# A change to a kernel

A Trainium2 kernel in Tile. Each change is traced through the code before it is run; then its result is given, and at the end why.

## The kernel

This version passes the check below.

~~~python
import math
from contextlib import ExitStack
import concourse.bass as bass
import concourse.tile as tile
from concourse import mybir
from concourse.masks import make_identity
from concourse._compat import with_exitstack
F32 = mybir.dt.float32
AF = mybir.ActivationFunctionType
ALU = mybir.AluOpType
AX = mybir.AxisListType
P = 128
EPS = 1e-5
def in_program_order(tc):
    last = {}
    for i in tc.nc.cur_bb.bb.instructions:
        if i.engine in last:
            tc.add_manual_dep(
                i,
                last[i.engine],
                mybir.DependencyInfo(mybir.DependencyClass.NoSync, mybir.DependencyReason.DATA),
                reason="program order",
            )
        last[i.engine] = i.name
@with_exitstack
def tile_xattn(
    ctx: ExitStack,
    tc: tile.TileContext,
    x: bass.AP,
    ctx_768: bass.AP,
    w_text: bass.AP,
    b_text: bass.AP,
    w_audio: bass.AP,
    b_audio: bass.AP,
    w_out: bass.AP,
    b_out: bass.AP,
    g1: bass.AP,
    beta1: bass.AP,
    g2: bass.AP,
    beta2: bass.AP,
    g_out: bass.AP,
    beta_out: bass.AP,
    out: bass.AP,
):
    nc = tc.nc
    B, L, D = x.shape
    S, DA = ctx_768.shape[1:]
    H = w_text.shape[1]
    ND, NA, NH = D // P, DA // P, H // P
    T = 4
    NG = L // (T * P)
    scale = 1.0 / math.sqrt(H)
    const = ctx.enter_context(tc.tile_pool(name="const", bufs=1))
    prep = ctx.enter_context(tc.tile_pool(name="prep", bufs=1))
    batch = ctx.enter_context(tc.tile_pool(name="batch", bufs=1))
    xio = ctx.enter_context(tc.tile_pool(name="xio", bufs=5))
    xqs = ctx.enter_context(tc.tile_pool(name="xqs", bufs=2))
    scrap = ctx.enter_context(tc.tile_pool(name="scrap", bufs=1))
    soft = ctx.enter_context(tc.tile_pool(name="soft", bufs=4))
    work = ctx.enter_context(tc.tile_pool(name="work", bufs=3))
    zs = ctx.enter_context(tc.tile_pool(name="zs", bufs=13))
    small = ctx.enter_context(tc.tile_pool(name="small", bufs=10))
    ps1 = ctx.enter_context(tc.tile_pool(name="ps1", bufs=1, space=bass.MemoryType.PSUM))
    ps2 = ctx.enter_context(tc.tile_pool(name="ps2", bufs=2, space=bass.MemoryType.PSUM))
    def bank(tag, name):
        return (ps2 if tag == "h" else ps1).tile([P, 4, P], F32, tag=tag, name=name)
    R = 32
    Q = P // R
    S1 = S + 1
    Y0 = P - S1
    YD = P
    def ypair(name):
        return ps2.tile([P, 8 * P], F32, tag="y", name=name)
    def load(name, shape, src):
        t = const.tile(shape, F32, name=name)
        nc.sync.dma_start(out=t, in_=src)
        return t
    cad = ctx_768.rearrange("b s d -> (b s) d")
    ca = {0: [load("ca0", [S, DA], cad[:S])]}
    wc = xqs.tile([P, ND, T, P], F32, tag="xq", name="wc").rearrange("p k t c -> p k (t c)")
    wcd = w_text.rearrange("(k p) h -> p k h", p=P)
    nc.sync.dma_start(out=wc[:, :2], in_=wcd[:, :2])
    nc.sync.dma_start(out=wc[:, 2:], in_=wcd[:, 2:])
    wa = load("wa", [P, NA, H], w_audio.rearrange("(k p) h -> p k h", p=P))
    ba = load("ba", [P, H], b_audio.partition_broadcast(P))
    vec_rows = const.tile([3 * NH, P], F32, name="vec_rows")
    for i, v in enumerate((g1, g2, beta2)):
        nc.sync.dma_start(
            out=vec_rows[i * NH : (i + 1) * NH, :], in_=v.rearrange("(j p) -> j p", p=P)
        )
    bc = load("bc", [P, H], b_text.partition_broadcast(P))
    groups = [(b, g) for b in range(B) for g in range(NG)]
    xs, xq = {}, {}
    def load_x(i):
        if i < len(groups):
            b, g = groups[i]
            t = xio.tile([P, T, D], F32, tag="x", name=f"x_{i}")
            nc.sync.dma_start(
                out=t,
                in_=x[b, g * T * P : (g + 1) * T * P, :].rearrange("(t p) d -> p t d", p=P),
            )
            xs[i] = t
    def spread_x(i):
        if i < len(groups):
            t = xqs.tile([P, Q, T, P], F32, tag="xq", name=f"xq_{i}")
            for a in range(Q):
                src = xs[i][a * R : (a + 1) * R].rearrange("j t (k q i) -> j q (t k) i", q=Q, i=R)
                for q in range(Q):
                    nc.sync.dma_start(
                        out=t[q * R : (q + 1) * R, a].rearrange("j t (k i) -> j (t k) i", i=R),
                        in_=src[:, q],
                    )
            xq[i] = t
    load_x(0)
    be1 = load("be1", [P, H], beta1.partition_broadcast(P))
    wo = load("wo", [P, NH, H], w_out.rearrange("(k p) h -> p k h", p=P))
    bo = load("bo", [P, H], b_out.partition_broadcast(P))
    spread_x(0)
    load_x(1)
    ca[1] = [
        load(f"ca{r}", [min(P, B * S - r), DA], cad[r : min(r + P, B * S)]) for r in range(S, B * S, P)
    ]
    go = load("go", [P, H], g_out.partition_broadcast(P))
    beo = load("beo", [P, H], beta_out.partition_broadcast(P))
    spread_x(1)
    ident = const.tile([P, P], F32, name="ident")
    make_identity(nc, ident)
    mhalf = const.tile([P, T], F32, name="mhalf")
    nc.gpsimd.memset(mhalf, -0.5)
    warm = const.tile([P, T], F32, name="warm")
    nc.scalar.activation(warm, mhalf, AF.Exp)
    pw = [ypair(f"wct_ps_{i}") for i in range(2)]
    def keep_warm(n):
        for i in range(n):
            nc.tensor.transpose(pw[1][:, (i % 4) * P : (i % 4 + 1) * P], ident, ident)
    def rsqrt(dst, v):
        nc.gpsimd.tensor_tensor(dst, v, mhalf[: v.shape[0], : v.shape[1]], ALU.pow)
    wct = const.tile([P, NH, D], F32, name="wct")
    bct = const.tile([P, NH, P], F32, name="bct")
    be1t = const.tile([P, NH, P], F32, name="be1t")
    vec = const.tile([P, 3 * NH], F32, name="vec")
    mu = [const.tile([P, ND, S1 + D], F32, name=f"mu_{i}") for i in range(2)]
    made, later = {}, {}
    def flat(t):
        return t.rearrange("p k q -> p (k q)")
    def prepare(batches, last_columns):
        b0, nb = batches[0], len(batches)
        in_slots = not last_columns
        N = nb * S
        N1 = N + last_columns
        blocks = [slice(r, min(r + P, N)) for r in range(0, N, P)]
        va, kn, mvs, krs = [], [], [], []
        def keyed_tile(name, chunks, n):
            t = prep.tile([P, chunks * (B - 1) * S], F32, name=f"{name}_{b0}", tag=name)
            return t[:, : chunks * n].rearrange("p (k n) -> p k n", n=n)
        cat = keyed_tile("cat", NA, N)
        vat = keyed_tile("vat", NH, N)
        kt = keyed_tile("kt", NH, N)
        kg = keyed_tile("kg", NH, N1)
        def turned_rows(rows, src, tag):
            n = rows.stop - rows.start
            pt = bank("prep" if in_slots or tag == "vat" else "et", f"{tag}_ps_{b0}_{rows.start}")
            for k in range(src.shape[1] // P):
                nc.tensor.transpose(
                    pt[:, k, :n], src[:n, k * P : (k + 1) * P], ident[:n, :n]
                )
            return pt[:, : src.shape[1] // P, :n]
        def product(rows, keys, weights, tag, m):
            n = rows.stop - rows.start
            pv = flat(bank("prep" if in_slots else "h", f"{tag}_ps_{b0}_{rows.start}"))
            for k in range(m):
                nc.tensor.matmul(
                    pv[:n, :],
                    lhsT=keys[:, k, rows],
                    rhs=weights[:, k, :],
                    start=(k == 0),
                    stop=(k == m - 1),
                )
            return pv[:n, :]
        for i, rows in enumerate(blocks):
            pt = turned_rows(rows, ca[b0][i], "cat")
            yield
            nc.scalar.copy(cat[:, :, rows], pt)
        yield
        def statistics(i, pv):
            n = pv.shape[0]
            va.append(prep.tile([P, H], F32, name=f"va_{b0}_{i}", tag=f"va{i}"))
            nc.vector.tensor_tensor(va[i][:n], pv, ba[:n], ALU.add)
            st = prep.tile([P, 6], F32, name=f"kst_{b0}_{i}", tag=f"kst{i}")
            nc.vector.bn_stats(st[:n], va[i][:n])
            mvs.append(prep.tile([P, 2], F32, name=f"kmv_{b0}_{i}", tag=f"kmv{i}"))
            nc.vector.bn_aggr(mvs[i][:n], st[:n])
            krs.append(prep.tile([P, 1], F32, name=f"kr_{b0}_{i}", tag=f"kr{i}"))
            nc.vector.tensor_scalar_add(krs[i][:n], mvs[i][:n, 1:2], EPS)
            rsqrt(krs[i][:n], krs[i][:n])
        def normed(i, n):
            kn.append(prep.tile([P, H], F32, name=f"kn_{b0}_{i}", tag=f"kn{i}"))
            nc.vector.tensor_scalar(
                kn[i][:n], va[i][:n], mvs[i][:n, 0:1], krs[i][:n], ALU.subtract, ALU.mult
            )
        for i, rows in enumerate(blocks):
            pv = product(rows, cat, wa, "va", NA)
            yield
            if i:
                normed(i - 1, P)
            statistics(i, pv)
        yield
        normed(len(blocks) - 1, pv.shape[0])
        for i, rows in enumerate(blocks):
            pt = turned_rows(rows, va[i], "vat")
            yield
            nc.scalar.copy(vat[:, :, rows], pt)
            pt = turned_rows(rows, kn[i], "kt")
            yield
            if last_columns:
                nc.vector.tensor_copy(kg[:, :, N:N1], bct[:, :, 0:1])
            for j in range(NH):
                nc.scalar.activation(
                    kt[:, j, rows],
                    pt[:, j, :],
                    AF.Identity,
                    scale=vec[:, NH + j : NH + j + 1],
                    bias=vec[:, 2 * NH + j : 2 * NH + j + 1],
                )
                nc.vector.tensor_scalar(
                    kg[:, j, rows], kt[:, j, rows], vec[:, j : j + 1], None, ALU.mult
                )
        yield
        per = min(ND, 4 * P // N1)
        for k0 in range(0, ND, per):
            pm = flat(bank("prep" if in_slots else "h", f"m_ps_{b0}_{k0}"))
            for k in range(k0, min(k0 + per, ND)):
                c = (k - k0) * N1
                for j in range(NH):
                    nc.tensor.matmul(
                        pm[:, c : c + N1],
                        lhsT=wct[:, j, k * P : (k + 1) * P],
                        rhs=kg[:, j, :],
                        start=(j == 0),
                        stop=(j == NH - 1),
                    )
            yield
            ks = slice(k0, min(k0 + per, ND))
            pm = pm[:, : per * N1].rearrange("p (k n) -> p k n", n=N1)
            for i, b in enumerate(batches):
                if b > 1:
                    later[b] = later.get(b) or batch.tile([P, ND, S], F32, name=f"m_{b}", tag=f"m{b}")
                m = later[b] if b > 1 else mu[b][:, :, :S]
                nc.scalar.copy(m[:, ks, :], pm[:, :, i * S : (i + 1) * S])
            if last_columns:
                nc.scalar.mul(mu[b0][:, ks, S:S1], pm[:, :, N:N1], 2.0)
        uws = [batch.tile([P, 2, S1], F32, name=f"uw_{b}", tag=f"uw{b}") for b in batches]
        vws = [batch.tile([P, H], F32, name=f"vw_{b0}_{i}", tag=f"vw{b0}_{i}") for i in range(len(blocks))]
        pu = flat(bank("prep", f"uw_ps_{b0}"))
        for i, (rows, keys, n) in enumerate(((bct, kg, N1), (be1t, kt, N))):
            for j in range(NH):
                nc.tensor.matmul(
                    pu[:, i * N1 : i * N1 + n],
                    lhsT=rows[:, j, :],
                    rhs=keys[:, j, :],
                    start=(j == 0),
                    stop=(j == NH - 1),
                )
        if nb == 1:
            by_batch = [vws[0][:S]]
        else:
            by_batch = [vws[0][:S]] + [
                batch.tile([S, H], F32, name=f"vw_{b}", tag=f"vwb{b}") for b in batches[1:]
            ]
        for b, uw, vw in zip(batches, uws, by_batch):
            made[b] = mu[b % 2], uw, vw
        yield
        for i, uw in enumerate(uws):
            for v in range(2):
                nc.vector.tensor_copy(uw[:, v, :S], pu[:, v * N1 + i * S : v * N1 + (i + 1) * S])
        if last_columns:
            nc.vector.tensor_scalar_add(uws[0][:, 0, S:], pu[:, N:N1], H * EPS)
        else:
            for uw in uws:
                nc.vector.tensor_copy(uw[:, 0, S:], made[0][1][:, 0, S:])
        for i, rows in enumerate(blocks):
            pv = product(rows, vat, wo, "vw", NH)
            yield
            nc.vector.tensor_tensor(vws[i][: pv.shape[0]], pv, bo[: pv.shape[0]], ALU.add)
        if nb > 1:
            for i, vw in list(enumerate(by_batch))[1:]:
                lo, hi = i * S, (i + 1) * S
                for r, rows in enumerate(blocks):
                    a, z = max(lo, rows.start), min(hi, rows.stop)
                    if a < z:
                        nc.sync.dma_start(
                            out=vw[a - lo : z - lo], in_=vws[r][a - rows.start : z - rows.start]
                        )
    NT = len(groups) * T
    turned = {}
    def turn(n):
        i, t = divmod(n, T)
        if n < NT:
            xt = work.tile([P, ND, P], F32, name=f"xt_{n}", tag="xt")
            nc.vector.transpose(
                xt.rearrange("p k (a j) -> p a k j", j=R),
                xq[i][:, :, t].rearrange("p a (k i) -> p a k i", i=R),
            )
            turned[n] = xt
    END = NT - 12
    CATCH_UP = (56, 58, 60, 62)
    NORMS = [1, 1, 1, 2] * 3
    batches, start = [], 0
    for size in [T] * (END // T) + [2] * 4 + [1] * 4:
        batches.append(range(start, start + size))
        start += size
    batch_of = {n: tiles for tiles in batches for n in tiles}
    def by_vector(n):
        return n % T == T - 1 or n >= NT - 2
    def applies(n):
        return 2 if n >= NT or n in CATCH_UP else 1
    def norms(n):
        if n < END:
            return bool(to_norm) and to_norm[0] % T == n % T
        return NORMS[n - END] if n - END < len(NORMS) else 2
    ys, state, kept = {}, {}, []
    class Batch:
        def __init__(self, tiles):
            f, self.tiles, self.m = tiles[0], tiles, len(tiles)
            self.uw, self.vw = made[groups[f // T][0]][1:]
            self.w = kept[0][:, groups[f // T][0], :S] if kept else self.uw[:, 1, :S]
            self.e = soft.tile([P, T, S1], F32, name=f"e_{f}", tag="e")
            def columns(name):
                return small.tile([P, T], F32, name=f"{name}_{f}", tag=name)
            self.ss, self.rs, self.mx, self.inv = map(columns, ("ss", "rs", "mx", "inv"))
            self.sz, self.sq, self.ro, self.nm = map(columns, ("sz", "sq", "ro", "nm"))
            self.z = {}
    def of(n):
        tiles = batch_of[n]
        f = tiles[0]
        if f not in state:
            state[f] = Batch(tiles)
        return state[f], slice(n - f, n - f + 1)
    def project(n, due):
        mub = made[groups[n // T][0]][0]
        xt = turned.pop(n)
        y = ypair(f"y_{n}")
        for k in reversed(range(ND)):
            w = S1 + min(k + 1, ND - 1) * P
            nc.tensor.matmul(
                y[:, Y0 : Y0 + w],
                lhsT=xt[:, k, :],
                rhs=mub[:, k, :w],
                start=(k == ND - 1),
                stop=(k == 0),
            )
            if k == ND - 1:
                nc.tensor.matmul(
                    y[:, Y0 + w : Y0 + w + P],
                    lhsT=xt[:, k, :],
                    rhs=mub[:, k, w : w + P],
                    start=True,
                    stop=True,
                )
                for s in due:
                    turn_weights(s, 0, s.m)
        ys[n] = y
    def score(n):
        i, t = divmod(n, T)
        y = ys.pop(n)
        s, c = of(n)
        e = s.e[:, n - s.tiles[0], :]
        nc.vector.tensor_tensor(e, y[:, Y0:YD], s.uw[:, 0, :], ALU.add)
        junk = scrap.tile([P, D], F32, name=f"junk_{n}", tag="junk")
        nc.vector.tensor_tensor_reduce(
            out=junk,
            in0=y[:, YD : YD + D],
            in1=xs[i][:, t, :],
            scale=1.0,
            scalar=e[:, S:S1],
            op0=ALU.mult,
            op1=ALU.add,
            accum_out=s.ss[:, c],
        )
    def row_scale(s):
        rs = s.rs[:, : s.m]
        nc.gpsimd.tensor_scalar(rs, s.ss[:, : s.m], H * EPS, None, ALU.max)
        rsqrt(rs, rs)
    def scale_scores(s):
        for q in range(s.m):
            e = s.e[:, q, :S]
            nc.vector.scalar_tensor_tensor(
                e, e, s.rs[:, q : q + 1], s.w, ALU.mult, ALU.add
            )
        nc.vector.tensor_reduce(s.mx[:, : s.m], s.e[:, : s.m, :S], AX.X, ALU.max, negate=True)
    def exponential(s):
        for q in range(s.m):
            c = slice(q, q + 1)
            e = s.e[:, q, :S]
            nc.scalar.activation(e, e, AF.Exp, bias=s.mx[:, c], accum_out=s.inv[:, c])
    def turn_weights(s, a, z):
        f = s.tiles[0]
        if a == 0:
            s.et = soft.tile([S, T, P], F32, name=f"et_{f}", tag="et")
        pe = bank("et", f"et_ps_{f}_{a}")
        for q in range(a, z):
            nc.tensor.transpose(pe[:S, q, :], s.e[:, q, :S], ident)
        nc.scalar.copy(s.et[:, a:z, :], pe[:S, a:z, :])
    def apply(n):
        s, c = of(n)
        s.h = getattr(s, "h", {})
        s.h[n] = flat(bank("h", f"h_{n}"))
        nc.tensor.matmul(
            s.h[n], lhsT=s.et[:, n - s.tiles[0], :], rhs=s.vw, start=True, stop=True
        )
    def residual(n):
        i, t = divmod(n, T)
        s, c = of(n)
        if n == s.tiles[0]:
            nc.vector.reciprocal(s.inv[:, : s.m], s.inv[:, : s.m])
        z = s.z[n] = zs.tile([P, H], F32, name=f"z_{n}", tag="z")
        nc.vector.scalar_tensor_tensor(
            z, s.h.pop(n), s.inv[:, c], xs[i][:, t, :], ALU.mult, ALU.add, accum_out=s.sz[:, c]
        )
    def squares(n):
        s, c = of(n)
        junk = scrap.tile([P, H], F32, name=f"sqj_{n}", tag="sqj")
        nc.scalar.activation(
            junk, s.z[n], AF.Square, bias=s.sz[:, c], scale=-float(H), accum_out=s.sq[:, c]
        )
    def deviations(n):
        s, c = of(n)
        m = s.m
        nc.scalar.mul(s.nm[:, :m], s.sz[:, :m], -1.0 / H)
        nc.gpsimd.tensor_scalar(
            s.ro[:, :m], s.sq[:, :m], float(H) ** -3, EPS, ALU.mult, ALU.add
        )
        rsqrt(s.ro[:, :m], s.ro[:, :m])
    def store(n):
        rows = out.rearrange("b l d -> (b l) d")
        nc.sync.dma_start(out=rows[n * P : (n + 1) * P, :], in_=of(n)[0].z[n])
    def norm_on_vector(n):
        s, c = of(n)
        z = s.z[n]
        nc.vector.scalar_tensor_tensor(z, z, s.nm[:, c], go, ALU.add, ALU.mult)
        nc.vector.scalar_tensor_tensor(z, z, s.ro[:, c], beo, ALU.mult, ALU.add)
        store(n)
    def norm_shift(s):
        f = s.tiles[0]
        s.no = small.tile([P, T], F32, name=f"no_{f}", tag="no")
        nc.vector.tensor_tensor(s.no[:, : s.m], s.nm[:, : s.m], s.ro[:, : s.m], ALU.mult)
    def norm_elsewhere(n):
        s, c = of(n)
        z = s.z[n]
        if not hasattr(s, "no"):
            norm_shift(s)
        nc.scalar.activation(z, z, AF.Identity, bias=s.no[:, c], scale=s.ro[:, c])
        yield
        nc.gpsimd.tensor_tensor(z, z, go, ALU.mult)
        nc.gpsimd.tensor_tensor(z, z, beo, ALU.add)
        store(n)
        yield
    steps = prepare([0], 1)
    keep_warm(12)
    next(steps)
    keep_warm(24)
    next(steps)
    next(steps)
    nmean = const.tile([P, ND], F32, name="nmean")
    for k in range(ND):
        nc.vector.tensor_reduce(nmean[:, k : k + 1], wc[:, k, :], AX.X, ALU.add)
        nc.vector.tensor_scalar_mul(nmean[:, k : k + 1], nmean[:, k : k + 1], -1.0 / H)
        if k % 2:
            nc.scalar.activation(
                wc[:, k, :], wc[:, k, :], AF.Identity, bias=nmean[:, k : k + 1], scale=1.0
            )
        else:
            nc.vector.tensor_scalar(wc[:, k, :], wc[:, k, :], nmean[:, k : k + 1], None, ALU.add)
    for j in range(NH):
        pt = pw[j % 2][:, (j // 2) * D : (j // 2 + 1) * D]
        for k in range(ND):
            nc.tensor.transpose(
                pt[:, k * P : (k + 1) * P], wc[:, k, j * P : (j + 1) * P], ident
            )
        if j == 1:
            next(steps)
        (nc.vector.tensor_copy if j % 2 else nc.scalar.copy)(wct[:, j, :], pt)
    pt = bank("h", "vec_ps")
    nc.tensor.transpose(pt[:, 0, : 3 * NH], vec_rows, ident[: 3 * NH, : 3 * NH])
    nc.vector.tensor_copy(vec, pt[:, 0, : 3 * NH])
    bmean = const.tile([P, 1], F32, name="bmean")
    nc.vector.tensor_reduce(bmean, bc, AX.X, ALU.add)
    nc.vector.tensor_scalar_mul(bmean, bmean, 1.0 / H)
    nc.vector.tensor_scalar(bc, bc, bmean, None, ALU.subtract)
    next(steps)
    pg = [ypair(f"g_ps_{i}") for i in range(2)]
    def gram(k):
        n = (k + 1) * P
        p = pg[k % 2][:, (k // 2) * D : (k // 2) * D + n]
        for j in range(NH):
            nc.tensor.matmul(
                p,
                lhsT=wct[:, j, k * P : (k + 1) * P],
                rhs=wct[:, j, :n],
                start=(j == 0),
                stop=(j == NH - 1),
            )
        u = mu[0][:, k, S1 : S1 + n]
        if k:
            nc.scalar.mul(u[:, : n - P], p[:, : n - P], 2.0)
        nc.vector.tensor_copy(u[:, n - P :], p[:, n - P :])
        nc.gpsimd.tensor_copy(mu[1][:, k, S1 : S1 + n], u)
    for k in range(ND - 1):
        gram(k)
    next(steps)
    for src, dst, f in ((bc, bct, 1.0), (be1, be1t, scale)):
        pt = bank("h", "rows_ps")
        for j in range(NH):
            nc.tensor.transpose(pt[:, j, :], src[:, j * P : (j + 1) * P], ident)
        nc.scalar.mul(dst, pt, f)
    next(steps)
    gram(ND - 1)
    turn(0)
    turn(1)
    next(steps)
    next(steps)
    at = {tiles[-1]: tiles for tiles in batches}
    to_apply, applied, to_norm, on_vector = [], [], [], []
    W_KEPT = 20
    def keep_w():
        kept.append(bank("prep", "w_ps"))
        for b in range(B):
            nc.scalar.copy(kept[0][:, b, :S], made[b][1][:, 1, :S])
    def ended(n, short):
        tiles = at.get(n, ())
        return [state[tiles[0]]] if tiles and (len(tiles) < T) == short else []
    n = 0
    while n < NT or applied or to_apply or to_norm or on_vector or n < NT + 3:
        i, t = divmod(n, T)
        if n < NT:
            b, g = groups[i]
            if t == 0:
                load_x(i + 2)
            if t == 2:
                spread_x(i + 2)
            if n == 2:
                steps = prepare(list(range(1, B)), 0)
                nc.gpsimd.tensor_copy(mu[1][:, :, S:S1], mu[0][:, :, S:S1])
            if t == 1 and g == 1 and b + 1 in later:
                nc.gpsimd.tensor_copy(mu[(b + 1) % 2][:, :, :S], later[b + 1])
        if n < NT:
            project(n, ended(n - 2, True))
        else:
            for s in ended(n - 2, True):
                turn_weights(s, 0, s.m)
        for s in ended(n - 2, True):
            to_apply += s.tiles
        if 0 < n <= NT:
            score(n - 1)
        ready = to_norm[: norms(n)]
        del to_norm[: len(ready)]
        elsewhere = [q for q in ready if not by_vector(q)]
        on_vector += [q for q in ready if by_vector(q)]
        elsewhere = [norm_elsewhere(q) for q in elsewhere]
        for p in elsewhere:
            next(p)
        scored = ended(n - 1, True) + ended(n - 1, False)
        for s in scored:
            row_scale(s)
        for p in elsewhere:
            next(p)
        if n == W_KEPT:
            keep_w()
        else:
            next(steps, None)
        turn(n + 2)
        for q in applied:
            residual(q)
        for s in scored:
            scale_scores(s)
        past, applied = applied, to_apply[: applies(n)]
        del to_apply[: len(applied)]
        for q in applied:
            apply(q)
        for s in ended(n - 2, False):
            turn_weights(s, 0, T // 2)
            to_apply += s.tiles[: T // 2]
        for s in ended(n - 3, False):
            turn_weights(s, T // 2, T)
            to_apply += s.tiles[T // 2 :]
        for q in past:
            squares(q)
        for s in scored:
            exponential(s)
        for q in past:
            if q == batch_of[q][-1]:
                deviations(q)
                to_norm.extend(batch_of[q])
        for q in on_vector[: 1 if n < NT else 2]:
            norm_on_vector(q)
            on_vector.remove(q)
        n += 1
    in_program_order(tc)
_INS = ["x", "ctx_768"] + [
    "L0_xattn_" + n
    for n in (
        "W_text", "b_text", "W_audio", "b_audio", "W_out", "b_out",
        "g1", "beta1", "g2", "beta2", "g_out", "beta_out",
    )
]
_OUTS = [((4, 2048, 512), "float32")]
def kernel(**inputs):
    import numpy as _np
    import concourse.bacc as _bacc
    import concourse.tile as _tile
    from concourse import mybir as _mybir
    from concourse.bass_utils import run_bass_kernel_spmd as _run
    nc = _bacc.Bacc("TRN2", target_bir_lowering=False, num_devices=1)
    arrays, args = {}, []
    for name in _INS:
        a = _np.ascontiguousarray(inputs[name])
        arrays[f"in_{name}_dram"] = a
        args.append(nc.dram_tensor(f"in_{name}_dram", a.shape, _mybir.dt.from_np(a.dtype), kind="ExternalInput").ap())
    for i, (shape, dtype) in enumerate(_OUTS):
        dt = _mybir.dt.from_np(_np.dtype(dtype))
        args.append(nc.dram_tensor(f"out_{i}_dram", shape, dt, kind="ExternalOutput").ap())
    with _tile.TileContext(nc) as tc:
        tile_xattn(tc, *args)
    r = _run(nc, [arrays], core_ids=[0])
    got = tuple(r.results[0][f"out_{i}_dram"] for i in range(len(_OUTS)))
    return got[0]
~~~

## The check

Each version is built for the chip and then run in the instruction-level simulator with its race detector on. The run must end, and the outputs must be finite and agree with the reference within bounds. A version can fail by a data race, a semaphore race, a deadlock, NaN or inf, wrong values, a read of memory that it has not written, or a refusal by the build. The simulator fills memory that was never written with NaN and refuses most reads of bytes that still belong to an earlier tile. Tile gives a tile its slot at its first write; tiles of one tag take their slots in the order in which the code first writes them, while other ready work may be reordered; a deadlock over slots is found when the kernel is built. The race detector takes semaphore waits and drains, with what follows from them, as order. Queue order serves between TensorE's matmuls and transposes, except in the row-tile case below; on another engine it does not order a compute instruction's write after an earlier compute instruction's read, whatever the distance. It also counts as data races, when nothing orders them, two engines on one PSUM bank and 32-partition quadrant, reads included; two matmuls from different row tiles of one tiling mode into one bank and quadrant; and two Pool instructions in which different Q7 cores both read or both write the same 16 partitions, the cores being counted from each operand's start partition. A wait on an engine's compute instruction covers its earlier compute instructions. Most reads of SBUF or PSUM bytes last written under another tensor's name are refused, padding included.

## Change 1, to the kernel above

~~~diff
--- before.py
+++ after.py
@@ -59,7 +59,7 @@
     soft = ctx.enter_context(tc.tile_pool(name="soft", bufs=4))
     work = ctx.enter_context(tc.tile_pool(name="work", bufs=3))
     zs = ctx.enter_context(tc.tile_pool(name="zs", bufs=13))
-    small = ctx.enter_context(tc.tile_pool(name="small", bufs=10))
+    small = ctx.enter_context(tc.tile_pool(name="small", bufs=8))
     ps1 = ctx.enter_context(tc.tile_pool(name="ps1", bufs=1, space=bass.MemoryType.PSUM))
     ps2 = ctx.enter_context(tc.tile_pool(name="ps2", bufs=2, space=bass.MemoryType.PSUM))
     def bank(tag, name):
@@ -67,10 +67,12 @@
     R = 32
     Q = P // R
     S1 = S + 1
-    Y0 = P - S1
-    YD = P
+    SH = S1 // 2
+    assert S1 == 2 * SH and Q == ND
     def ypair(name):
         return ps2.tile([P, 8 * P], F32, tag="y", name=name)
+    def parts(y):
+        return y.rearrange("p (q m) -> p q m", q=Q)
     def load(name, shape, src):
         t = const.tile(shape, F32, name=name)
         nc.sync.dma_start(out=t, in_=src)
@@ -102,20 +104,20 @@
             xs[i] = t
     def spread_x(i):
         if i < len(groups):
-            t = xqs.tile([P, Q, T, P], F32, tag="xq", name=f"xq_{i}")
-            for a in range(Q):
-                src = xs[i][a * R : (a + 1) * R].rearrange("j t (k q i) -> j q (t k) i", q=Q, i=R)
-                for q in range(Q):
-                    nc.sync.dma_start(
-                        out=t[q * R : (q + 1) * R, a].rearrange("j t (k i) -> j (t k) i", i=R),
-                        in_=src[:, q],
-                    )
+            b, g = groups[i]
+            t = xqs.tile([P, T, Q, P], F32, tag="xq", name=f"xq_{i}")
+            rows = x[b, g * T * P : (g + 1) * T * P, :].rearrange("(a j) c -> j a c", j=R)
+            for q in range(Q):
+                nc.sync.dma_start(
+                    out=t[q * R : (q + 1) * R].rearrange("j t a c -> j (t a) c"),
+                    in_=rows[:, :, q * P : (q + 1) * P],
+                )
             xq[i] = t
-    load_x(0)
+    spread_x(0)
     be1 = load("be1", [P, H], beta1.partition_broadcast(P))
     wo = load("wo", [P, NH, H], w_out.rearrange("(k p) h -> p k h", p=P))
     bo = load("bo", [P, H], b_out.partition_broadcast(P))
-    spread_x(0)
+    load_x(0)
     load_x(1)
     ca[1] = [
         load(f"ca{r}", [min(P, B * S - r), DA], cad[r : min(r + P, B * S)]) for r in range(S, B * S, P)
@@ -139,7 +141,9 @@
     bct = const.tile([P, NH, P], F32, name="bct")
     be1t = const.tile([P, NH, P], F32, name="be1t")
     vec = const.tile([P, 3 * NH], F32, name="vec")
-    mu = [const.tile([P, ND, S1 + D], F32, name=f"mu_{i}") for i in range(2)]
+    mu = [const.tile([P, ND, Q, SH + P], F32, name=f"mu_{i}") for i in range(2)]
+    def halves(t):
+        return t.rearrange("p (q m) -> p q m", q=2)
     made, later = {}, {}
     def flat(t):
         return t.rearrange("p k q -> p (k q)")
@@ -213,7 +217,7 @@
             pt = turned_rows(rows, kn[i], "kt")
             yield
             if last_columns:
-                nc.vector.tensor_copy(kg[:, :, N:N1], bct[:, :, 0:1])
+                nc.vector.tensor_scalar_mul(kg[:, :, N:N1], bct[:, :, 0:1], 2.0)
             for j in range(NH):
                 nc.scalar.activation(
                     kt[:, j, rows],
@@ -242,13 +246,13 @@
             yield
             ks = slice(k0, min(k0 + per, ND))
             pm = pm[:, : per * N1].rearrange("p (k n) -> p k n", n=N1)
-            for i, b in enumerate(batches):
-                if b > 1:
-                    later[b] = later.get(b) or batch.tile([P, ND, S], F32, name=f"m_{b}", tag=f"m{b}")
-                m = later[b] if b > 1 else mu[b][:, :, :S]
-                nc.scalar.copy(m[:, ks, :], pm[:, :, i * S : (i + 1) * S])
             if last_columns:
-                nc.scalar.mul(mu[b0][:, ks, S:S1], pm[:, :, N:N1], 2.0)
+                for k in range(k0, ks.stop):
+                    nc.scalar.copy(mu[b0][:, k, :2, :SH], halves(pm[:, k - k0, :]))
+            else:
+                for i, b in enumerate(batches):
+                    later[b] = later.get(b) or batch.tile([P, ND, S1], F32, name=f"m_{b}", tag=f"m{b}")
+                    nc.scalar.copy(later[b][:, ks, :S], pm[:, :, i * S : (i + 1) * S])
         uws = [batch.tile([P, 2, S1], F32, name=f"uw_{b}", tag=f"uw{b}") for b in batches]
         vws = [batch.tile([P, H], F32, name=f"vw_{b0}_{i}", tag=f"vw{b0}_{i}") for i in range(len(blocks))]
         pu = flat(bank("prep", f"uw_ps_{b0}"))
@@ -274,7 +278,7 @@
             for v in range(2):
                 nc.vector.tensor_copy(uw[:, v, :S], pu[:, v * N1 + i * S : v * N1 + (i + 1) * S])
         if last_columns:
-            nc.vector.tensor_scalar_add(uws[0][:, 0, S:], pu[:, N:N1], H * EPS)
+            nc.vector.tensor_scalar(uws[0][:, 0, S:], pu[:, N:N1], 0.5, H * EPS, ALU.mult, ALU.add)
         else:
             for uw in uws:
                 nc.vector.tensor_copy(uw[:, 0, S:], made[0][1][:, 0, S:])
@@ -299,7 +303,7 @@
             xt = work.tile([P, ND, P], F32, name=f"xt_{n}", tag="xt")
             nc.vector.transpose(
                 xt.rearrange("p k (a j) -> p a k j", j=R),
-                xq[i][:, :, t].rearrange("p a (k i) -> p a k i", i=R),
+                xq[i][:, t].rearrange("p a (k i) -> p a k i", i=R),
             )
             turned[n] = xt
     END = NT - 12
@@ -341,22 +345,16 @@
         xt = turned.pop(n)
         y = ypair(f"y_{n}")
         for k in reversed(range(ND)):
-            w = S1 + min(k + 1, ND - 1) * P
-            nc.tensor.matmul(
-                y[:, Y0 : Y0 + w],
-                lhsT=xt[:, k, :],
-                rhs=mub[:, k, :w],
-                start=(k == ND - 1),
-                stop=(k == 0),
-            )
+            for h in range(2):
+                cols = slice(SH * h, SH + (k + 1) * R)
+                nc.tensor.matmul(
+                    parts(y)[:, 2 * h : 2 * h + 2, cols],
+                    lhsT=xt[:, k, :],
+                    rhs=mub[:, k, 2 * h : 2 * h + 2, cols],
+                    start=(k == ND - 1),
+                    stop=(k == 0),
+                )
             if k == ND - 1:
-                nc.tensor.matmul(
-                    y[:, Y0 + w : Y0 + w + P],
-                    lhsT=xt[:, k, :],
-                    rhs=mub[:, k, w : w + P],
-                    start=True,
-                    stop=True,
-                )
                 for s in due:
                     turn_weights(s, 0, s.m)
         ys[n] = y
@@ -365,12 +363,14 @@
         y = ys.pop(n)
         s, c = of(n)
         e = s.e[:, n - s.tiles[0], :]
-        nc.vector.tensor_tensor(e, y[:, Y0:YD], s.uw[:, 0, :], ALU.add)
-        junk = scrap.tile([P, D], F32, name=f"junk_{n}", tag="junk")
+        nc.vector.tensor_tensor(
+            halves(e), parts(y)[:, :2, :SH], halves(s.uw[:, 0, :]), ALU.add
+        )
+        yu = parts(y)[:, :, SH : SH + P]
         nc.vector.tensor_tensor_reduce(
-            out=junk,
-            in0=y[:, YD : YD + D],
-            in1=xs[i][:, t, :],
+            out=yu,
+            in0=yu,
+            in1=xs[i][:, t, :].rearrange("p (q m) -> p q m", q=Q),
             scale=1.0,
             scalar=e[:, S:S1],
             op0=ALU.mult,
@@ -473,9 +473,12 @@
             nc.vector.tensor_scalar(wc[:, k, :], wc[:, k, :], nmean[:, k : k + 1], None, ALU.add)
     for j in range(NH):
         pt = pw[j % 2][:, (j // 2) * D : (j // 2 + 1) * D]
-        for k in range(ND):
-            nc.tensor.transpose(
-                pt[:, k * P : (k + 1) * P], wc[:, k, j * P : (j + 1) * P], ident
+        for q in range(Q):
+            nc.tensor.matmul(
+                pt.rearrange("p (k q i) -> p q k i", q=Q, i=R)[:, q],
+                lhsT=wc[:, q, j * P : (j + 1) * P],
+                rhs=ident.rearrange("p (k i) -> p k i", i=R),
+                is_transpose=True,
             )
         if j == 1:
             next(steps)
@@ -496,15 +499,16 @@
             nc.tensor.matmul(
                 p,
                 lhsT=wct[:, j, k * P : (k + 1) * P],
-                rhs=wct[:, j, :n],
+                rhs=wct[:, j, :n].rearrange("p (k q i) -> p q k i", q=Q, i=R),
                 start=(j == 0),
                 stop=(j == NH - 1),
             )
-        u = mu[0][:, k, S1 : S1 + n]
+        p = p.rearrange("p (q m) -> p q m", q=Q)
+        u = mu[0][:, k, :, SH : SH + (k + 1) * R]
         if k:
-            nc.scalar.mul(u[:, : n - P], p[:, : n - P], 2.0)
-        nc.vector.tensor_copy(u[:, n - P :], p[:, n - P :])
-        nc.gpsimd.tensor_copy(mu[1][:, k, S1 : S1 + n], u)
+            nc.scalar.mul(u[:, :, : k * R], p[:, :, : k * R], 2.0)
+        nc.vector.tensor_copy(u[:, :, k * R :], p[:, :, k * R :])
+        nc.gpsimd.tensor_copy(mu[1][:, k, :, SH : SH + (k + 1) * R], u)
     for k in range(ND - 1):
         gram(k)
     next(steps)
@@ -521,6 +525,7 @@
     next(steps)
     at = {tiles[-1]: tiles for tiles in batches}
     to_apply, applied, to_norm, on_vector = [], [], [], []
+    M_MOVED = 3
     W_KEPT = 20
     def keep_w():
         kept.append(bank("prep", "w_ps"))
@@ -540,9 +545,11 @@
                 spread_x(i + 2)
             if n == 2:
                 steps = prepare(list(range(1, B)), 0)
-                nc.gpsimd.tensor_copy(mu[1][:, :, S:S1], mu[0][:, :, S:S1])
-            if t == 1 and g == 1 and b + 1 in later:
-                nc.gpsimd.tensor_copy(mu[(b + 1) % 2][:, :, :S], later[b + 1])
+            if t == M_MOVED and g == NG - 1 and b + 1 < B:
+                m = later[b + 1]
+                nc.gpsimd.tensor_copy(m[:, :, S:S1], mu[0][:, :, 1, SH - 1 : SH])
+                for k in range(ND):
+                    nc.gpsimd.tensor_copy(mu[(b + 1) % 2][:, k, :2, :SH], halves(m[:, k, :]))
         if n < NT:
             project(n, ended(n - 2, True))
         else:
~~~

### Trace

1. The hunks, in the diff's order.
 - `small` goes from `bufs=10` to 8, for nine [P,4] tags.
 - `Y0`/`YD` give way to `SH`, an assert and `parts(y)`, a view [P,4,256] of the two-bank y tile.
 - `spread_x` fills `xq` as [P,T,Q,P] straight from DRAM. `load_x(0)` and `spread_x(0)` change places.
 - `mu` becomes [P,ND,Q,SH+P], and `halves` is new.
 - `kg`'s last column takes 2·bct. `uws` takes 0.5 of its product.
 - In `prepare`, batch 0 goes straight to `mu[0]`. Every other batch, 1 included, goes to `later[b]` [P,ND,S1].
 - `turn` indexes `xq[i][:, t]`.
 - `project` issues two matmuls per k. `score` reads the new view and writes its product back into PSUM.
 - The `wct` transposes and `gram` permute columns.
 - `M_MOVED = 3` moves `later[b+1]` into `mu` at t 3 of the last group.

2. Sizes. D=H=512, so ND=NH=4; B=4, NG=4, NT=64. From `out` of 4×2048 rows, groups=16 and T=4 give NT=64. S is not printed. The pu bank needs 2·3·S ≤ 512, so S ≤ 85, and the assert needs S odd. S=77 fits (S1=78, SH=39) and is used below.

3. Is the feature permutation consistent? `xq[q*32+j, t, a, c]` holds x[t·128+a·32+j, q·128+c]. The 32×32 transpose puts feature q·128+k·32+i at partition q·32+i of chunk k. The new transposes put row (k i) of `wc[:, q]` at column k·128+q·32+i of `wct`, the same map. The column-mean code works on `wc` before this and does not depend on the order. Consistent.

4. Is the transpose form legal? `is_transpose=True` takes lhsT=data and rhs=identity, matching out = in.T @ identity. The output and the identity are both viewed [P,4,32], fp32, inside one bank. No start is given, so the builder's default applies. The four transposes write disjoint columns, so nothing should accumulate if that default is the first-matmul flag. A small uncertainty stays.

5. Gram. `rhs` in order (q k i) has (k+1)·128 columns, and p regrouped as (q m) gives feature q·128+m, the natural order of `xs`. For k=2, m 0..63 is doubled and 64..95 single; for k=0 only the single part exists. This is the symmetric form, counted once. The output is flat while rhs is 4-D. The element counts agree, and the Trainium skill does not say that shapes must match.

6. Project. At k=3, h=0 writes parts 0 and 1, columns 0..166 (334 values, bank 0) with start. h=1 writes parts 2 and 3, columns 39..166 (bank 1) with start. Then k=2,1,0 accumulate on columns up to 135, 103 and 71, inside what k=3 set. Each start clears only its own bank, as the Trainium skill's PSUM page has it. The never-written columns of `mu` (q 2,3 below 39, and the tails for k<3) lie outside the `cols` slices.

7. Score. The add reads one PSUM input. `tensor_tensor_reduce` has in0 in PSUM, in1 in SBUF and a 4-byte fp32 output in place over `yu`. One PSUM tensor input is legal, and so is the fp32 write. The score halves lie in columns 0..38, disjoint from 39..166. The next use of the slot starts both banks with start, so the Vector write cannot leak. Closed by `start=(k == ND - 1)` for both h.

8. Constants. The last column of pm is 2·W·b, copied unscaled into q=1, column 38. pu's last column is 2·b·b, halved, plus H·EPS. Both equal the old values.

9. Slots. In `small`, the last nine batches are 48..51 (size 4), four pairs from 52, then 60, 61, 62, 63. Batch 63 takes the slot of batch 48..51, whose deviations fall near n=57. Those are normed by about n=61, before `score(63)` at n=64. For `xq`, `spread_x(i+2)` comes at t=2 and the last turn of group i at t=1. At the start, xq_1 waits on `wc`, which nothing behind it in the sync queue feeds. No cycle appears.

10. Space. mu +2496, scrap −2048, m1 +1248, small −2·9·32=−576 bytes: +1120 net per partition. DA is not printed, so the total cannot be formed.

11. The move. Is `later[b + 1]` complete when it is read? For b=0 the condition `t == M_MOVED and g == NG - 1` holds at n=15, at the top of the iteration, before that iteration's `next(steps, None)`. `prepare([1,2,3])` is created at n=2 and its first `next` is also at n=2. So 13 calls (n=2..14) are done when the move is written.

12. The yields with N=231: blocks 0:128 and 128:231. cat gives 2, then 1 (3). Products give 2 (5), then 1 (6). vat/kt give 4 (10), then 1 (11). For m, N1=231, so `per` = min(4, 512//231) = 2 and k0 = 0, 2. The matmuls for k0=0 end at yield 12, those for k0=2 at yield 13. Call 13 (n=14) runs the copies `later[b][:, 0:2, :S]` and then stops at yield 13. The copies for ks 2:4 come in call 14, at n=15, below the move.

13. So at n=15 Pool is given `nc.gpsimd.tensor_copy(mu[1][:, k, :2, :SH], halves(m[:, k, :]))` for k=0..3. For k=2 and k=3, columns 0..76 of `later[1]` have no writer yet in the code. Only column S was filled, by the line just before. Tag `m1` is in `batch` with one buffer and no earlier owner. The tile exists and has its slot, so no KeyError or missing slot arises. Dependencies follow program order, so the later ScalarE copy becomes a write after the read and cannot come first.

14. Does the count depend on S? Two blocks hold for 3S > 128, and k0 has two values for S from 43 to 85. `W_KEPT = 20` fits this: call 17, the last, falls at n=18. The old code wrote `mu[1]` directly in call 14 at n=15, just before `project(16)`, and its move at g 1 skipped b=0 since 1 was not in `later`. For b=1 and 2 (n=31, 47) the new move finds full tiles.

15. Forecast. The permuted algebra, PSUM banks and slots hold. The fault on every schedule is the move at n=15, which reads `later[1]` for k=2,3 before any write. The simulator's NaN fill is what it would read. The fault is an unwritten read first, with NaN in batch 1's scores as its consequence. Lesser doubts are the default start of the transposes and 1120 bytes of space.

Verdict before the run: it reads memory that it has not written, or goes out of bounds (chance of passing: 7 in 100).

### Result

The version read memory that it had not written, or went out of bounds.

~~~text
RuntimeError: Attempt to read data for sbuf tensor m_1_822 (id: 137) accessed memory that's partially uninitialized
~~~

## Trying a fix

Step 13 found this fault. `m_1_822` is likely `later[1]`, tag `m1`, and "partially uninitialized" fits its chunks from the second `k0`, still uncopied at n=15. The move must follow that iteration's `next(steps, None)`, call 14, and precede `project(16)`.

~~~diff
--- before.py
+++ after.py
@@ -546,9 +546,4 @@
             if n == 2:
                 steps = prepare(list(range(1, B)), 0)
-            if t == M_MOVED and g == NG - 1 and b + 1 < B:
-                m = later[b + 1]
-                nc.gpsimd.tensor_copy(m[:, :, S:S1], mu[0][:, :, 1, SH - 1 : SH])
-                for k in range(ND):
-                    nc.gpsimd.tensor_copy(mu[(b + 1) % 2][:, k, :2, :SH], halves(m[:, k, :]))
         if n < NT:
             project(n, ended(n - 2, True))
@@ -577,4 +572,9 @@
             next(steps, None)
         turn(n + 2)
+        if t == M_MOVED and g == NG - 1 and b + 1 < B:
+            m = later[b + 1]
+            nc.gpsimd.tensor_copy(m[:, :, S:S1], mu[0][:, :, 1, SH - 1 : SH])
+            for k in range(ND):
+                nc.gpsimd.tensor_copy(mu[(b + 1) % 2][:, k, :2, :SH], halves(m[:, k, :]))
         for q in applied:
             residual(q)
~~~

Call 14 now writes the last chunks of `later[1]` before the Pool copies in program order, and `project(16)` follows them. For n=31 and 47 the tiles are already full. Past NT, `b + 1 < B` is false. The Pool queue waits on a ScalarE copy that needs nothing later, so no cycle appears. A wrong value or race that the first stop hid remains the main risk. Chance of passing: 85 in 100.

The patched version passed the check.

The run confirms that the order was the fault; the patched version was not run on a chip. The patch cures it: the move stays, but now stands behind `turn(n + 2)`, so Pool gets it later in the iteration, still before `project(16)`. "The move must follow" is too strong: an added `next(steps, None)` ahead of the old place would by count do as well (not run).

## Why change 1 failed

The rule, from the check as stated, is that bytes must be written before they are read; Tile's dependencies follow program order and cannot bring a later copy forward. Before the change `prepare` wrote batch 1 straight into `mu[1]`, with no staging read to come too early.

A chip would be harmed too: by the code, Pool would move old SBUF bytes into `mu[1]`, and tiles of batch 1 would be projected with them.

The trace in hindsight. The trace's forecast was right, by the real cause. Steps 11 to 13 decided it, and their count of calls holds.

Step 6 is false in "columns up to 135, 103 and 71": with SH=39 the last columns are 134, 102 and 70; its conclusion stands.

S=77 in step 2 is a guess; step 14 frees the finding from it for S from 43 to 85. Step 4's doubt about the default start, step 5's about shapes and step 10's about space are settled for the build and simulator by the patched version, which leaves those lines alone.

To carry over. When a consumer is pinned to a loop index and its producer is a generator stepped once per iteration, count the yields up to the producer's last write of the bytes that the consumer reads, and compare the call that makes this write with the consumer's place in the body. Count afresh when a buffer that was written directly becomes a staging tile with its own move.
